# A change to a kernel

A Trainium2 kernel in raw Bass. Each change is traced through the code before it is run; then its result is given, and at the end why.

## The inputs

From the reference program:

~~~python
kernel_name = 'mk_decoder_preln_d2_seqx_r8_6e50c3'
~~~

The reference program's inputs, by name, type and shape:

~~~text
x: float32 [2, 256, 512]
ctx_4096: float32 [2, 512, 512]
L0_attn_wq: float32 [512, 512]
L0_attn_wk: float32 [512, 16]
L0_attn_wv: float32 [512, 16]
L0_attn_wo: float32 [512, 512]
L0_xattn_x1_scale: float32 [1]
L0_xattn_x1_zp: float32 [1]
L0_xattn_x2_scale: float32 [1]
L0_xattn_x2_zp: float32 [1]
L0_ffn_W_base: float32 [512, 512]
L0_ffn_b_base: float32 [512]
L0_ffn_W_router: float32 [8, 512]
L0_ffn_A: float32 [8, 16, 512]
L0_ffn_B: float32 [8, 512, 16]
L1_attn_wq: float32 [512, 512]
L1_attn_bq: float32 [512]
L1_attn_wk: float32 [512, 512]
L1_attn_bk: float32 [512]
L1_attn_wv: float32 [512, 512]
L1_attn_bv: float32 [512]
L1_attn_wl: float32 [512, 512]
L1_attn_bl: float32 [512]
L1_xattn_Wq: float32 [1536, 512]
L1_xattn_Wk: float32 [384, 512]
L1_xattn_Wv: float32 [384, 512]
L1_xattn_Wo: float32 [512, 1536]
L1_ffn_W_org: float32 [512, 512]
L1_ffn_lora_down: float32 [8, 512, 64]
L1_ffn_lora_up: float32 [8, 64, 512]
L1_ffn_lora_keys: float32 [8, 128]
L1_ffn_Wq: float32 [128, 512]
~~~

## The kernel

This version passes the check below. Parts that the changes do not touch are left out, as marked.

~~~python
from contextlib import ExitStack
import math
import concourse.bass as bass
from concourse import mybir
F32 = mybir.dt.float32
F32R = mybir.dt.float32r
BF16 = mybir.dt.bfloat16
ALU = mybir.AluOpType
ACT = mybir.ActivationFunctionType
AX = mybir.AxisListType.X
HEADS1 = "p (t h) -> p h t"
D = 512
B = 2
T = 256
P = 128
NI = T // P
C = D // P
NH, HD = 32, 16
NG = P // 4
KV, GQ, XD = 4, 4, 96
CTX = 512
SX = CTX + T
E0, R0 = 8, 16
E1, R1 = 8, 64
EPS = 1e-5
BIG = 2.0 ** 100
ROUND = 12582912.0
SX_SCALE = 1.0 / math.sqrt(XD)
ITEMS = [("wq0", 4, 512, 0), ("wkv0", 4, 32, 1), ("ctxn0", 4, 512, None), ("ctxn1", 4, 512, None), ("wo0", 4, 512, 2),
         ("wbase", 4, 512, 0), ("wexp", 4, E0 * R0 + E0, 1), ("wexpb", 1, 512, 2),
         ("wq1", 4, 512, 1), ("wk1", 4, 512, 0), ("wv1", 4, 512, 2),
         ("wxk", 4, 384, 0), ("wxv", 4, 384, 1), ("ctxt0", 4, 512, 2), ("ctxt1", 4, 512, 2)]
ITEMS += [(f"{n}{kv}", r, c, (2 + 2 * kv + j) % 3) for kv in range(KV) for j, (n, r, c) in enumerate([("wxq", 4, 384), ("wxo", 3, 512)])]
ITEMS += [("wdown", 4, 512, 1), ("worg", 4, 512, 2), ("wup", 4, 512, 0)]
LOW_ON_VECTOR = ("wq0", "wk1")
ITEM = {name: k for k, (name, _, _, _) in enumerate(ITEMS)}
SCHEDULE = [("norm", 0, 0), ("turn", 0, 0), ("w", "wq0"), ("norm", 0, 1), ("w", "wkv0"), ("consts",), ("qkv0", 0), ("turn", 0, 1), ("qkv0", 1),
            ("ctxq", 0), ("w", "wo0"), ("smax0", 0), ("mrow0", 0),
            ("att0", 0, 1, 0, 8), ("mrow0", 1), ("att0", 0, 1, 8, 9), ("ctxq", 1), ("att0", 1, None, 0, 2), ("last0", 0), ("att0", 1, None, 2, 4), ("out0", 0), ("norm", 1, 0), ("att0", 1, None, 4, 5), ("turn", 1, 0),
            ("quant", 0), ("norm", 2, 0), ("att0", 1, None, 5, 7), ("turn", 2, 0), ("w", "wbase"), ("att0", 1, None, 7, 9),
            ("w", "wexp"), ("last0", 1), ("ffn0a", 0), ("out0", 1), ("w", "wexpb"), ("ffn0b", 0), ("norm", 1, 1), ("turn", 1, 1), ("quant", 1),
            ("norm", 2, 1), ("turn", 2, 1), ("norm", 3, 0), ("ffn0a", 1), ("w", "wq1"), ("turn", 3, 0), ("ffn0b", 1), ("norm", 3, 1),
            ("w", "wk1"), ("w", "wv1"), ("qkv1", 0), ("turn", 3, 1), ("qkv1", 1), ("qk1", 0), ("w", "wxk"), ("qk1", 1), ("soft1", 0), ("w", "wxv"), ("pv1", 0),
            ("soft1", 1), ("w", "ctxt0"), ("out1", 0), ("pv1", 1), ("norm", 4, 0), ("out1", 1), ("kvctx", 0), ("turn", 4, 0), ("norm", 4, 1), ("w", "ctxt1"), ("kvlat", 0),
            ("kvctx", 1), ("w", "wxq0"), ("turn", 4, 1), ("kvlat", 1)]
UNITS4 = [(kv, b) for kv in range(KV) for b in range(B)]
SCHEDULE += [("w", "wxo0")]
for n in range(len(UNITS4) + 2):
    new, now, old = [UNITS4[m] if 0 <= m < len(UNITS4) else None for m in (n, n - 1, n - 2)]
    if new:
        SCHEDULE += [("q4", *new, 0)]
    if old:
        SCHEDULE += [("turn4", *old)]
    if n == len(UNITS4) + 1:
        SCHEDULE += [("turn", 5, 0)]
    if new:
        SCHEDULE += [("q4", *new, 1)]
    if old:
        SCHEDULE += [("out4", *old)]
    if n == len(UNITS4):
        SCHEDULE += [("norm", 5, 0)]
    if n == 0:
        SCHEDULE += [("smax4", *new)]
# ... lines 64 to 70 left out
    if new:
        SCHEDULE += [("mrow4", *new)]
SCHEDULE += [("w", "wup"), ("ffn1a", 0), ("norm", 5, 1), ("ffn1b", 0), ("turn", 5, 1), ("ffn1a", 1), ("ffn1b", 1)]
def program(nc, dram, out, counts, schedule):
    found, total, sems = {}, {}, {}
    ctx = ExitStack()
    def semaphore(kind):
        if kind not in sems:
            sems[kind] = ctx.enter_context(nc.semaphore(kind))
        return sems[kind]
    def ev(kind, *key, by=1):
        total[kind] = total.get(kind, 0) + by
        found[(kind, *key)] = total[kind]
        return semaphore(kind), by
    def on(kind, *key):
        return semaphore(kind), counts.get((kind, *key), 1)
    def so_far(kind):
        return semaphore(kind), total[kind]
    place, banks_of = {}, {}
    def bank(pe, ring, key, *drains):
        n = banks_of.get(id(ring), 0)
        banks_of[id(ring)] = n + 1
        tile, readers = ring[n % len(ring)]
        for reader in readers:
            pe.wait_ge(*on(*reader))
        readers[:] = drains
        place[key] = tile
        return tile
    with ctx:
        def sb(name, shape, dt=F32):
            return ctx.enter_context(nc.sbuf_tensor(name, shape, dt))
        X = sb("X", [P, B * NI, D])
        H = sb("H", [P, NI, D])
        HH = sb("HH", [P, B, C, T], F32R)
        HL = sb("HL", [P, B, C, T], F32R)
        at = (nc.sbuf_base + 31) // 32 * 32
        STK = sb("STK", [P, 16384], F32R)
        ARENA = nc.alloc_sbuf_tensor_at("ARENA", [P, 16384], F32, offset=at)
        STAGE = [sb(f"stage{n}", [P, 2048]) for n in range(2)]
        WH = [sb(f"WH{n}", [P, 2048], F32R) for n in range(3)]
        WL = [sb(f"WL{n}", [P, 2048], F32R) for n in range(3)]
        PTS = sb("PTS", [P, 3072])
        PT = [PTS[:, n * 1536:(n + 1) * 1536] for n in range(2)]
        VX = sb("VX", [P, 5184])
        SG = sb("SG", [P, 2048], F32R)
        ON = sb("ON", [P, 1024])
        KS0 = sb("KS0", [P, B, T], F32R)
        KL0 = sb("KL0", [HD, B, T], F32R)
        V0 = sb("V0", [P, B, NI, 3 * HD])
        ONE0 = sb("ONE0", [P, 3 * HD])
        MT = sb("MT", [NH, T], F32R)
        MX = sb("MX", [P, B, NI, NH])
        NMX = sb("NMX", [P, B, 4, NI * 8])
        ident = sb("ident", [P, P])
        identb = sb("identb", [P, P], BF16)
        onesb = sb("onesb", [P, P], BF16)
        mask_s = sb("mask_s", [P, P], BF16)
        mask_t = sb("mask_t", [P, P], BF16)
        tri = sb("tri", [P, E0, E0])
        stats = sb("stats", [P, NI, 6])
        mv = sb("mv", [P, NI, 2])
        var = sb("var", [P, NI])
        rstd = sb("rstd", [P, NI])
        minushalf = sb("minushalf", [P, NI])
        sc = sb("sc", [P, 16])
        rden = sb("rden", [P, NH])
        rt = sb("rt", [P, NI, 4, E0])
        rc = sb("rc", [P, NI, 2, E0 * E0])
        small = sb("small", [P, 64])
        keys_t = sb("keys_t", [P, E1])
        wqx = sb("wqx", [P, C, P])
        ringA = [(ctx.enter_context(nc.psum_tensor(f"psA{n}", [P, 512], F32)), []) for n in range(5)]
        ringB = [(ctx.enter_context(nc.psum_tensor(f"psB{n}", [P, 512], F32)), []) for n in range(3)]
        def q2n(b):
            return VX[:, b * 1024:(b + 1) * 1024].bitcast(BF16).rearrange("p (c n) -> p c n", c=C)
        def corr(b):
            return VX[:, 2048 + b * 512:2560 + b * 512]
        bias0 = VX[:, 3072:3584]
        def q1t(b):
            return VX[:, 3584 + b * 512:4096 + b * 512].bitcast(BF16).rearrange("p (c t) -> p c t", c=C)
        q1n = VX[:, 4608:5120].bitcast(BF16).rearrange("p (i n) -> p i n", i=NI)
        bias1 = VX[:, 0:2 * D].rearrange("p (n f) -> p n f", n=2)
        bias1v = VX[:, 2 * D:3 * D]
        def hv(b, s):
            o = b * 2048 + s * 1024
            return STK[:, o:o + 1024].rearrange("p (c t) -> p c t", c=C)
        def nat1(n):
            return ARENA[:, 4096 + n * 1024:5120 + n * 1024]
        def tok1(b, n, i):
            o = 6144 + b * 4096 + n * 2048 + i * 1024
            return ARENA[:, o:o + 1024]
        def vnat1(i):
            return PTS[:, 2048 + i * 512:2560 + i * 512]
        def probs1(r):
            return PTS[:, r * 512:(r + 1) * 512]
        def turned1(r):
            return ARENA[:, 14336 + r * 512:14848 + r * 512]
        def val1(b, i):
            o = 2328 + (2 * b + i) * 544
            return VX[:, o:o + 544]
        def heads1(ap):
            return ap.rearrange(HEADS1, t=32)
        def vx(b):
            return VX[:, b * 2328:(b + 1) * 2328].rearrange("p (s k d) -> p s k d", s=6, k=KV)
        def qs0(b):
            return STK[:, b * 8192:(b + 1) * 8192].rearrange("p (h t) -> p h t", h=NH)
        def kx(b, half):
            o = b * 6144 + half * 3072
            return STK[:, o:o + 3072].rearrange("p (k s) -> p k s", k=KV)
        LAG4 = 2
        def slot4(st):
            return PT[st // 3][:, st % 3 * 512:(st % 3 + 1) * 512].rearrange("p (h q) -> p h q", h=2)
        def qx(n, half):
            o = 12288 + (n % 2) * 2048 + half * 1024
            return STK[:, o:o + 1024].rearrange("p (h t) -> p h t", h=GQ)
# ... lines 186 to 190 left out
        def half0(t, g):
            o = HD if g % 2 == 0 else 0
            return t[..., o:o + 2 * HD]
        def item(name):
            _, r, c, slot = ITEMS[ITEM[name]]
            return tuple(w[slot][:, 0:r * c].rearrange("p (r c) -> p r c", r=r) for w in (WH, WL))
        def plain(ap):
            return ap.bitcast(F32)
        last_use = {"wq0": ("p_v0", 1), "wkv0": ("p_v0", 1), "wo0": ("p_y", "out0", 1, 1), "wbase": ("p_y", "ffn0", 1, 1),
                    "wexp": ("p_g0", 1), "wexpb": ("p_y", "ffn0", 1, 1), "wq1": ("p_q1", 1, 0, 1), "wk1": ("p_q1", 1, 1, 1),
                    "wv1": ("p_q1", 1, 2, 1), "wxk": ("p_kx", "kvlat", 1, 2), "wxv": ("p_vx", "kvlat", 1, 1),
# ... lines 202 to 205 left out
        scratch0 = nc.dram_tensor("scratch0", (B, 2, D, T), F32, kind="Internal").ap()
# ... lines 207 to 210 left out
        def _(pe):
            def split_mm(o, sh, sl, mh, ml, first, last):
                pe.matmul(o, sh, mh, start=first, stop=False)
                pe.matmul(o, sh, ml, start=False, stop=False)
                return pe.matmul(o, sl, mh, start=False, stop=last)
            def scores0(pe, b, n):
                if n == 0:
# ... lines 218 to 222 left out
                per = 4 // (i + 1)
                t = bank(pe, ringA, ("s0", b, n), ("m0", b, n))
                tv = t[:, :].rearrange("p (h k) -> p h k", h=per)
                pe.matmul(tv[:, :, i * P:(i + 1) * P], identb[:, :], mask_s[:, :].unsqueeze(1).broadcast_to([P, per, P]),
                          start=True, stop=False, skip_group_check=True)
                for j in range(per):
                    last = pe.matmul(tv[:, j, :], qs0(b)[0:ROWS0, g * per + j, i * P:(i + 1) * P], KS0[0:ROWS0, b, 0:(i + 1) * P],
                                     start=False, stop=True, skip_group_check=True)
                last.then_inc(*ev("p_s0", b, n))
            def scores4(pe, kv, b, n):
                i, h, j = n // 8, n // 2 % 4, n % 2
                if n == 0:
                    pe.wait_ge(*on("q4_low", kv, b, 1))
                    pe.wait_ge(*on("kx_low", "kvlat", b, 2))
                    if kv == KV - 1:
                        pe.wait_ge(*on("d_kxp", "kvlat", 1))
                if n == 6:
                    pe.wait_ge(*on("d_q4p", kv, b))
                t = bank(pe, ringA, ("s4", kv, b, n), ("m4", kv, b, n))
                pe.matmul(t[:, 0:384], qx(2 * kv + b, 0)[0:XD, h, i * P:(i + 1) * P], kx(b, 0)[0:XD, kv, j * 384:(j + 1) * 384],
                          start=True, stop=True).then_inc(*ev("p_s4", kv, b, n))
            def values0(pe, b, g):
                pt = PT[g % 2]
                q, e = divmod(g, 2)
                pe.wait_ge(*on("e0", b, g, 2))
                if e == 0:
                    bank(pe, ringB, ("o0", b, q), ("normed0", b, q))
                t = place[("o0", b, q)]
                for at, now, late in ((0, half0(V0[:, b, 0, :], g), half0(V0[:, b, 1, :], g)), (T, half0(ONE0, g), half0(ONE0, g))):
                    for h in range(4):
                        pe.matmul(t[32 * h:32 * h + 32, at:at + T], now, pt[:, h * T:(h + 1) * T],
                                  start=e == 0 and at == 0, stop=False, skip_group_check=True)
                    for h in range(4):
                        last = pe.matmul(t[32 * h:32 * h + 32, at + P:at + T], late, pt[:, 4 * T + h * P:4 * T + (h + 1) * P],
                                         start=False, stop=True, skip_group_check=True)
                last.then_inc(*ev("p_o0", b, g))
            pe.wait_ge(*on("ident"))
            for step in schedule:
                what, *k = step
                if what == "turn":
                    s, b = k
                    for i in range(NI):
                        pe.wait_ge(*on("h", s, b, i))
                        if s == 1:
                            t = bank(pe, ringA, ("hT", s, b, i), ("q1T", b, i))
                            tv = t[:, 0:256].bitcast(BF16)
                            for c in range(C):
                                last = pe.transpose(tv[:, c * P:(c + 1) * P], q1n[:, i, c * P:(c + 1) * P], identb[:, :])
                        else:
                            t = bank(pe, ringA, ("hT", s, b, i), ("h_low", s, b, i))
# ... lines 273 to 275 left out
                elif what == "qkv0":
# ... lines 277 to 298 left out
                    last.then_inc(*ev("p_v0", b))
                elif what == "smax0":
                    b, = k
                    for n in range(24):
                        scores0(pe, b, n)
                elif what == "mrow0":
                    b, = k
                    pe.wait_ge(*on("m0", b, 23))
                    t = bank(pe, ringA, ("mr0", b), ("mrow0", b))
                    for i in range(NI):
                        last = pe.transpose(t[0:NH, i * P:(i + 1) * P], MX[:, b, i, :], ident[:, :])
                    last.then_inc(*ev("p_mr0", b))
                elif what == "att0":
                    b, other, g0, g1 = k
                    pe.wait_ge(*on(f"d_m0_{b}"))
                    pe.wait_ge(*on("v0_out", b))
                    for g in range(g0, g1):
                        if g < NH // 4:
                            if other is not None:
                                for n in range(3 * g, 3 * g + 3):
                                    scores0(pe, other, n)
                            for j in range(2):
                                t = bank(pe, ringA, ("t0", b, g, j), ("e0", b, g, j))
                                tv = t[:, :].rearrange("p (h q) -> p h q", h=2)
                                pe.matmul(tv[:, :, 0:P], identb[:, :], mask_t[:, :].unsqueeze(1).broadcast_to([P, 2, P]),
                                          start=True, stop=False, skip_group_check=True)
                                pe.matmul(tv, KS0[0:ROWS0, b, 0:P], qs0(b)[0:ROWS0, g * 4 + j * 2:g * 4 + j * 2 + 2, :],
                                          start=False, stop=True, skip_group_check=True).then_inc(*ev("p_t0", b, g, j))
                            t = bank(pe, ringA, ("t0", b, g, 2), ("e0", b, g, 2))
                            tv = t[:, :].rearrange("p (h q) -> p h q", h=4)
                            pe.matmul(tv, identb[:, :], mask_t[:, :].unsqueeze(1).broadcast_to([P, 4, P]),
                                      start=True, stop=False, skip_group_check=True)
                            pe.matmul(tv, KS0[0:ROWS0, b, P:T], qs0(b)[0:ROWS0, g * 4:g * 4 + 4, P:T],
                                      start=False, stop=True, skip_group_check=True).then_inc(*ev("p_t0", b, g, 2))
                        if g >= 1:
                            values0(pe, b, g - 1)
                elif what == "out0":
                    b, = k
                    pe.wait_ge(*on("split", "wo0"))
                    wh, wl = item("wo0")
                    pe.wait_ge(*on("ot0_low", b, C - 1))
                    for i in range(NI):
                        t = bank(pe, ringA, ("y", "out0", b, i), ("x", "out0", b, i))
                        for c in range(C):
                            last = split_mm(t[:, :], HH[:, b, c, i * P:(i + 1) * P], HL[:, b, c, i * P:(i + 1) * P],
                                            wh[:, c, :], wl[:, c, :], c == 0, c == C - 1)
                        last.then_inc(*ev("p_y", "out0", b, i))
                elif what == "quant":
                    b, = k
                    pe.wait_ge(*on("q2", b))
                    t = bank(pe, ringA, ("cs", b), ("corr", b))
                    for c in range(C):
                        last = pe.matmul(t[:, :], onesb[:, :], q2n(b)[:, c, :], start=c == 0, stop=c == C - 1)
                    last.then_inc(*ev("p_cs", b))
                    for i in range(NI):
                        pe.wait_ge(*on("q1T", b, i))
                        t = bank(pe, ringA, ("y", "quant", b, i), ("x1t", b, i))
                        for c in range(C):
                            last = pe.matmul(t[:, :], q1t(b)[:, c, i * P:(i + 1) * P], q2n(b)[:, c, :], start=c == 0, stop=c == C - 1)
                        last.then_inc(*ev("p_y", "quant", b, i))
                elif what == "ffn0a":
# ... lines 360 to 362 left out
                    wh, wl = item("wexp")
                    t = bank(pe, ringA, ("g0", b), ("hw", b, NI - 1))
                    n = E0 * R0 + E0
                    for i in range(NI):
# ... lines 367 to 372 left out
                    for i in range(NI):
                        t = bank(pe, ringB, ("y", "ffn0", b, i), ("x", "ffn0", b, i))
                        for c in range(C):
                            split_mm(t[:, :], HH[:, b, c, i * P:(i + 1) * P], HL[:, b, c, i * P:(i + 1) * P],
                                     wh[:, c, :], wl[:, c, :], c == 0, False)
                elif what == "ffn0b":
                    b, = k
# ... lines 380 to 387 left out
                    for i in range(NI):
                        split_mm(place[("y", "ffn0", b, i)][:, :], sgh[:, 0, i * P:(i + 1) * P], sgh[:, 1, i * P:(i + 1) * P], wh[:, 0, :], wl[:, 0, :],
                                 False, True).then_inc(*ev("p_y", "ffn0", b, i))
                elif what == "qkv1":
                    b, = k
# ... lines 393 to 405 left out
                elif what == "qk1":
# ... lines 407 to 412 left out
                    for r0 in (0, 2):
                        for i in range(NI):
                            q, key = heads1(tok1(b, 0, i)), heads1(tok1(b, 1, i))
                            for g in range(8):
                                for c in range(4):
                                    for r in (r0, r0 + 1):
                                        rows, token = slice(32 * r, 32 * r + HD), c * 8 + g
                                        last = pe.matmul(place[("s1", b, r)][32 * c:32 * c + 32, (i * 8 + g) * 32:(i * 8 + g) * 32 + 32],
                                                         q[rows, :, token], key[rows, :, token], start=True, stop=True, skip_group_check=True)
                        last.then_inc(*ev("p_s1", b, r0))
                elif what == "pv1":
# ... lines 424 to 426 left out
                    for r0 in (0, 2):
# ... lines 428 to 430 left out
                        for i in range(NI):
                            v = heads1(val1(b, i))
                            for g in range(8):
                                for r in (r0, r0 + 1):
                                    for c in range(4):
                                        rows, at = slice(32 * c, 32 * c + 32), i * 8 + g
                                        last = pe.matmul(place[("s1", b, c)][32 * r:32 * r + 32, at * 17:at * 17 + 17],
                                                         turned1(r)[rows, at * 32:at * 32 + 32], v[rows, :, r * 8 + g], start=True, stop=True, skip_group_check=True)
                    last.then_inc(*ev("p_o1", b))
                elif what in ("kvctx", "kvlat"):
# ... lines 441 to 485 left out
                elif what == "att4":
                    kv, b, other, h0, h1 = k
                    n = 2 * kv + b
                    if h0 == 0:
# ... lines 490 to 494 left out
                    def values4(s):
                        hp, st = divmod(s, 6)
                        pt = slot4(st)
                        pe.wait_ge(*on("e4", kv, b, s))
                        for i in range(NI):
                            for j in range(2):
                                h = 2 * hp + j
                                last = pe.matmul(place[("o4", kv, b, i)][:, h * (XD + 1):(h + 1) * (XD + 1)], pt[:, j, i * P:(i + 1) * P], vx(b)[:, st, kv, :],
                                                 start=s == 0 and j == 0, stop=st == 5, skip_group_check=True)
                        last.then_inc(*ev("p_o4", kv, b, s))
                    for s in range(3 * h0, 3 * h1):
# ... lines 506 to 508 left out
                        o = t[:, :].rearrange("p (h q) -> p h q", h=2)
                        pe.matmul(o, kx(b, 0)[0:XD + 1, kv, ks], qx(n, 0)[0:XD + 1, 2 * hp:2 * hp + 2, :], start=True, stop=False)
                        pe.matmul(o, kx(b, 0)[0:XD, kv, ks], qx(n, 1)[0:XD, 2 * hp:2 * hp + 2, :], start=False, stop=False)
                        pe.matmul(o, kx(b, 1)[0:XD, kv, ks], qx(n, 0)[0:XD, 2 * hp:2 * hp + 2, :], start=False, stop=True).then_inc(*ev("p_t4", kv, b, s))
                        if other:
                            for m in range((4 * s + 2) // 3, (4 * s + 6) // 3):
                                scores4(pe, *other, m)
                        if s >= LAG4:
                            values4(s - LAG4)
# ... lines 518 to 539 left out
                elif what == "ffn1a":
# ... lines 541 to 548 left out
                    t = bank(pe, ringA, ("cs1", b), ("cexp", b))
                    pe.matmul(t[0:1, 0:E1], small[:, 36:37], keys_t[:, :], start=True, stop=True).then_inc(*ev("p_cs1", b))
                    pe.wait_ge(*on("split", "wdown"))
                    wh, wl = item("wdown")
# ... lines 553 to 583 left out
        def _(act):
            def high0(act, b, c):
                act.wait_ge(*on("p_v0", b))
                act.wait_ge(*on("normed0", b, c))
                act.activation(HH[:, b, c, :], on0, ACT.Copy).then_inc(*ev("ot0_high", b, c))
            for step in schedule:
# ... lines 590 to 621 left out
                elif what == "mrow0":
                    b, = k
                    act.wait_ge(*on("p_mr0", b))
                    if b:
                        act.wait_ge(*on("d_m0_0"))
                    act.activation(MT[:, :], place[("mr0", b)][0:NH, 0:T], ACT.Copy, scale=-1.0).then_inc(*ev("mrow0", b))
                elif what == "att0":
                    b, other, g0, g1 = k
                    for g in range(g0, g1):
# ... lines 631 to 636 left out
                        for j in range(3):
                            act.wait_ge(*on("p_t0", b, g, j))
                            act.activation(PT[g % 2][:, j * 512:(j + 1) * 512], place[("t0", b, g, j)][:, :], ACT.Exp,
                                           scale=0.25).then_inc(*ev("e0", b, g, j))
                        if g in (3, 5, 7):
                            high0(act, b, (g - 3) // 2)
# ... lines 643 to 727 left out
        def _(dve):
            def link(ins):
                ins.then_inc(*ev("v_step"))
                dve.wait_ge(semaphore("v_step"), total["v_step"])
            def maxima0(dve, b, n):
                i, g = (0, n) if n < 8 else (1, n - 8)
                per = 4 // (i + 1)
                dve.wait_ge(*on("p_s0", b, n))
                dve.tensor_reduce(MX[:, b, i, g * per:(g + 1) * per], place[("s0", b, n)][:, :].rearrange("p (h k) -> p h k", h=per),
                                  AX, ALU.max).then_inc(*ev("m0", b, n))
            def normed0(dve, b, c):
                dve.wait_ge(*on("p_o0", b, 2 * c + 1))
                if b or c:
                    dve.wait_ge(*so_far("normed0"))
                    dve.wait_ge(*so_far("ot0_low"))
                t = place[("o0", b, c)]
                link(dve.reciprocal(rsum0, t[:, T:2 * T]))
                dve.tensor_tensor(out=on0, in0=t[:, 0:T], in1=rsum0, op=ALU.mult).then_inc(*ev("normed0", b, c))
            def low0(dve, b, c):
                dve.wait_ge(*on("ot0_high", b, c))
                low(HL[:, b, c, :], on0, HH[:, b, c, :], ("ot0_low", b, c))
            def maxima4(dve, kv, b, n0, n1):
                if n0 == 0 and (kv or b):
                    dve.wait_ge(*on("p_mr4", *UNITS4[2 * kv + b - 1]))
                for n in range(n0, n1):
                    dve.wait_ge(*on("p_s4", kv, b, n))
                    dve.tensor_reduce(small[:, n:n + 1], place[("s4", kv, b, n)][:, 0:384], AX, ALU.max).then_inc(*ev("m4", kv, b, n))
                if n1 == 16:
                    dve.wait_ge(*on("m4", kv, b, 15))
                    dve.tensor_reduce(small[:, 16:24], small[:, 0:16].rearrange("p (g j) -> p g j", j=2), AX, ALU.max).then_inc(*ev("m4s", kv, b))
            def low(o, t, high, key):
                dve.tensor_tensor(out=o, in0=t, in1=plain(high), op=ALU.subtract).then_inc(*ev(*key))
# ... lines 760 to 776 left out
            for step in schedule:
# ... lines 778 to 785 left out
                elif what == "norm":
# ... lines 787 to 796 left out
                    link(last)
                    dve.tensor_scalar(var[:, :], mv[:, :, 1], EPS, None, ALU.add).then_inc(*ev("var", s, b))
                    dve.wait_ge(*on("rstd", s, b))
                    for i in range(NI):
# ... lines 801 to 815 left out
                elif what == "turn":
                    s, b = k
                    if s != 1:
# ... lines 819 to 826 left out
                        if s == 5:
                            link(dve.tensor_tensor(out=small[:, 32:36], in0=small[:, 24:28], in1=small[:, 28:32], op=ALU.add))
                            dve.tensor_scalar(small[:, 32:36], small[:, 32:36], 1.0 / T, None, ALU.mult).then_inc(*ev("mean", b))
                elif what == "qkv0":
                    b, = k
# ... lines 832 to 856 left out
                elif what == "out0":
                    b, = k
                    for i in range(NI):
                        dve.wait_ge(*on("p_y", "out0", b, i))
                        x = X[:, 2 * b + i, :]
                        dve.tensor_tensor(out=x, in0=place[("y", "out0", b, i)][:, :], in1=x, op=ALU.add).then_inc(*ev("x", "out0", b, i))
                    dve.wait_ge(*on("x", "out0", b, NI - 1))
                elif what == "ctxq":
                    b, = k
# ... lines 866 to 886 left out
                elif what == "ffn0a":
# ... lines 888 to 896 left out
                    for i in range(NI):
# ... lines 898 to 902 left out
                        dve.tensor_tensor(out=gt, in0=other, in1=own, op=ALU.is_gt)
                        link(dve.tensor_tensor(out=eq, in0=other, in1=own, op=ALU.is_equal))
                        dve.wait_ge(*on("consts"))
                        link(dve.tensor_tensor(out=eq, in0=eq, in1=tri[:, :, :], op=ALU.mult))
                        link(dve.tensor_tensor(out=gt, in0=gt, in1=eq, op=ALU.add))
                        link(dve.tensor_reduce(rt[:, i, 2, :], gt, AX, ALU.add))
                        link(dve.tensor_scalar(rt[:, i, 2, :], rt[:, i, 2, :], 2.0, None, ALU.is_lt))
                        link(dve.tensor_tensor(out=rt[:, i, 3, :], in0=rt[:, i, 2, :], in1=ex, op=ALU.mult))
                        link(dve.tensor_reduce(small[:, 10 + i:11 + i], rt[:, i, 3, :], AX, ALU.add))
                        link(dve.reciprocal(small[:, 12 + i:13 + i], small[:, 10 + i:11 + i]))
                        link(dve.tensor_scalar(rt[:, i, 3, :], rt[:, i, 3, :], small[:, 12 + i:13 + i], 2.0, ALU.mult, ALU.mult))
                        dve.tensor_tensor(out=ON[:, i * D:i * D + P].rearrange("p (e r) -> p e r", e=E0),
                                          in0=tv[:, i, 0:E0 * R0].rearrange("p (e r) -> p e r", e=E0),
                                          in1=rt[:, i, 3, :].unsqueeze(2).broadcast_to([P, E0, R0]), op=ALU.mult).then_inc(*ev("hw", b, i))
                elif what == "ffn0b":
                    b, = k
# ... lines 919 to 928 left out
                elif what == "qkv1":
                    b, = k
                    if b == 0:
                        dve.wait_ge(*on("p_t0", 1, 7, 2))
                        for n in range(2):
                            dve.memset(nat1(n).rearrange("p (h x) -> p h x", x=32)[:, :, HD:32], 0.0)
# ... lines 935 to 954 left out
                elif what == "soft1":
                    b, = k
                    def top(r):
                        dve.wait_ge(*on("p_s1", b, r // 2 * 2))
                        dve.tensor_reduce(NMX[:, b, r, :], place[("s1", b, r)][:, :].rearrange("p (g k) -> p g k", k=32),
                                          AX, ALU.max, negate=True).then_inc(*ev("top1", b, r))
                    def sub(r):
                        dve.wait_ge(*on("top1", b, r))
                        if b:
                            dve.wait_ge(*on("turned1", 0, r))
                        dve.tensor_tensor(out=probs1(r).rearrange("p (g k) -> p g k", k=32), in0=place[("s1", b, r)][:, :].rearrange("p (g k) -> p g k", k=32),
                                          in1=NMX[:, b, r, :].unsqueeze(2).broadcast_to([P, NI * 8, 32]), op=ALU.add).then_inc(*ev("sub1", b, r))
                    def turned(r):
                        dve.wait_ge(*on("e1", b, r))
                        if b:
                            dve.wait_ge(*on("p_o1", 0))
                        dve.transpose(turned1(r), probs1(r)).then_inc(*ev("turned1", b, r))
# ... lines 972 to 983 left out
                elif what == "out1":
# ... lines 985 to 991 left out
                    for c in range(4):
                        dve.tensor_tensor(out=ON[:, :].rearrange("p (i d t) -> p i t d", i=NI, d=HD)[:, :, c * 8:c * 8 + 8, :],
                                          in0=views[c][:, :, 0:HD].rearrange("p (i g) d -> p i g d", i=NI),
                                          in1=sums[:, c, :].rearrange("p (i g) -> p i g", i=NI).unsqueeze(3).broadcast_to([P, NI, 8, HD]),
                                          op=ALU.mult).then_inc(*ev("normed1", b, c))
                    dve.wait_ge(*on("normed1", b, 3))
# ... lines 998 to 1021 left out
                elif what == "att4":
                    kv, b, other, h0, h1 = k
                    if other:
                        maxima4(dve, *other, 4 * h0, 4 * h1)
                    for i in range(NI if h1 == GQ else 0):
                        dve.wait_ge(*on("p_o4", kv, b, 11))
                        tv = place[("o4", kv, b, i)][:, 0:GQ * (XD + 1)].rearrange("p (h d) -> p h d", h=GQ)
                        if kv or b or i:
                            dve.wait_ge(*so_far("on4"))
                        link(dve.reciprocal(rden[:, 4 * i:4 * i + 4], tv[:, :, XD]))
                        if kv or b:
                            dve.wait_ge(*on("p_ot4", *UNITS4[2 * kv + b - 1], i))
                        dve.tensor_tensor(out=ON[:, i * 384:(i + 1) * 384].rearrange("p (h d) -> p h d", h=GQ), in0=tv[:, :, 0:XD],
                                          in1=rden[:, 4 * i:4 * i + 4].unsqueeze(2).broadcast_to([P, GQ, XD]), op=ALU.mult).then_inc(*ev("on4", kv, b, i))
                elif what == "turn4":
                    kv, b = k
# ... lines 1038 to 1048 left out
                elif what == "ffn1a":
# ... lines 1050 to 1053 left out
                    link(dve.tensor_reduce(small[0:1, 40:41], place[("cs1", b)][0:1, 0:E1], AX, ALU.max))
                    dve.tensor_scalar(small[0:1, 41:42], small[0:1, 40:41], -1.0 / math.sqrt(128.0), None, ALU.mult).then_inc(*ev("cmax", b))
                    dve.wait_ge(*on("cexp", b))
                    link(dve.tensor_reduce(small[0:1, 42:43], small[0:1, 48:56], AX, ALU.add))
                    link(dve.reciprocal(small[0:1, 43:44], small[0:1, 42:43]))
                    link(dve.tensor_scalar(small[0:1, 56:64], small[0:1, 48:56], small[0:1, 43:44], None, ALU.mult))
                    dve.tensor_copy(expand[0:1, :].rearrange("p (e r) -> p e r", e=E1), small[0:1, 56:64].unsqueeze(2).broadcast_to([1, E1, R1])).then_inc(*ev("coef", b))
                    dve.wait_ge(*on("p_cc", b))
                    dve.tensor_copy(small[:, 44:48], place[("cc", b)][:, 0:4]).then_inc(*ev("cc", b))
# ... lines 1063 to 1077 left out
        def _(pool):
            def load(n):
                if n >= len(ITEMS):
                    return
                name, r, c, _ = ITEMS[n]
                if n >= 2:
                    before, _, _, slot = ITEMS[n - 2]
                    pool.wait_ge(*(on("q2", int(before[-1])) if slot is None else on("split_v" if before in LOW_ON_VECTOR else "split", before)))
                pool.dma_start(STAGE[n % 2][:, 0:r * c].rearrange("p (r c) -> p r c", r=r),
                               dram[name].rearrange("(r p) c -> p r c", p=P)).then_inc(*ev(f"d_stage{n % 2}", name, by=16))
            load(0)
            load(1)
            pool.memset(ident[:, :], 0.0).then_inc(*ev("zeros"))
            pool.wait_ge(*on("zeros"))
            pool.affine_select(out=ident[:, :], in_=ident[:, :], compare_op=ALU.not_equal, fill=1.0, base=0, pattern=[[-1, P]],
                               channel_multiplier=1).then_inc(*ev("ident"))
            pool.memset(minushalf[:, :], -0.5).then_inc(*ev("minushalf"))
            pool.wait_ge(*on("minushalf"))
            loaded = 2
            for step in schedule:
                what, *k = step
                if what == "consts":
                    pool.memset(identb[:, :], 0.0)
                    pool.memset(mask_s[:, :], 0.0)
                    pool.memset(mask_t[:, :], 0.0)
                    pool.memset(tri[:, :, :], 1.0).then_inc(*ev("flat"))
                    pool.wait_ge(*on("flat"))
                    pool.affine_select(out=identb[:, :], in_=identb[:, :], compare_op=ALU.not_equal, fill=1.0, base=0, pattern=[[-1, P]], channel_multiplier=1)
                    pool.affine_select(out=mask_s[:, :], in_=mask_s[:, :], compare_op=ALU.is_ge, fill=-BIG, base=0, pattern=[[-1, P]], channel_multiplier=1)
                    pool.affine_select(out=mask_t[:, :], in_=mask_t[:, :], compare_op=ALU.is_ge, fill=-BIG, base=0, pattern=[[1, P]], channel_multiplier=-1)
                    pool.affine_select(out=tri[:, :, :], in_=tri[:, :, :], compare_op=ALU.is_gt, fill=0.0, base=0,
                                       pattern=[[1, E0], [-1, E0]], channel_multiplier=0).then_inc(*ev("consts"))
                elif what == "w":
                    name, = k
                    n = ITEM[name]
                    _, r, c, slot = ITEMS[n]
                    while loaded <= n:
                        load(loaded)
                        loaded += 1
                    before = [m for m in range(n) if ITEMS[m][3] == slot]
                    if before:
                        pool.wait_ge(*on(*last_use[ITEMS[before[-1]][0]]))
                    if name not in LOW_ON_VECTOR:
                        pool.wait_ge(*on("split_high", name))
                        pool.tensor_tensor(out=WL[slot][:, 0:r * c], in0=STAGE[n % 2][:, 0:r * c], in1=plain(WH[slot][:, 0:r * c]),
                                           op=ALU.subtract).then_inc(*ev("split", name))
                    while loaded <= min(n + 2, len(ITEMS) - 1):
                        load(loaded)
                        loaded += 1
                elif what == "kvlat" and k[0] == 1:
                    pool.wait_ge(*on("p_s1", 1, 2))
                    pool.wait_ge(*so_far("rstd"))
                    pool.wait_ge(*on("consts"))
                    pool.wait_ge(*on("d_kxp", "kvlat", 1))
                    for b in range(B):
                        pool.memset(plain(kx(b, 0)[XD:XD + 1, :, :]), 1.0).then_inc(*ev("kx_ones"))
                        pool.wait_ge(*so_far("kx_ones"))
                elif what == "turn" and k[0] == 3:
                    _, b = k
                    pool.wait_ge(*on("p_t0", 1, 7, 2))
                    pool.wait_ge(*on("h_low", 3, b, NI - 1))
                    for s, full in enumerate((HH, HL)):
                        for c in range(4):
                            ins = pool.tensor_copy(hv(b, s).rearrange("p c (i r t) -> p (c i) r t", i=NI, r=4)[:, :, c, :].rearrange("p n (r g) -> p n r g", r=4),
                                                   plain(full[:, b, :, :]).rearrange("p c (i r t) -> p (c i) r t", i=NI, r=4)[:, :, :, c * 8:c * 8 + 8])
                    ins.then_inc(*ev("hv", b))
                elif what == "qkv1":
                    b, = k
                    pool.wait_ge(*on("d_bias1"))
                    for i in range(NI):
                        pool.wait_ge(*on("vflat1", b, i))
                        pool.tensor_tensor(out=vnat1(i), in0=vnat1(i), in1=bias1v, op=ALU.add).then_inc(*ev("vnat1", b, i))
                elif what == "norm":
                    s, b = k
                    pool.wait_ge(*on("var", s, b))
                    pool.tensor_tensor(out=rstd[:, :], in0=var[:, :], in1=minushalf[:, :], op=ALU.pow).then_inc(*ev("rstd", s, b))
        @block.sync
        def _(sp):
            sp.dma_start(X[:, 0:2, :], dram["x"][0:T, :].rearrange("(i p) d -> p i d", p=P)).then_inc(*ev("d_x0", by=16))
            sp.dma_start(sc[:, 0:4], dram["scales"].partition_broadcast(P)).then_inc(*ev("d_sc", by=16))
            sp.dma_start(X[:, 2:4, :], dram["x"][T:2 * T, :].rearrange("(i p) d -> p i d", p=P)).then_inc(*ev("d_x1", by=16))
            sp.dma_start(bias0, dram["bias0"].partition_broadcast(P)).then_inc(*ev("d_bias0", by=16))
            sp.dma_start(keys_t[:, :], dram["keys"]).then_inc(*ev("d_mix", by=16))
            sp.dma_start(wqx[:, :, :], dram["wqx"].rearrange("(c p) k -> p c k", p=P)).then_inc(*ev("d_mix", by=16))
            sp.wait_ge(*on("consts_v"))
            sp.dma_start(plain(STK[4 * HD:ROWS0, :]).rearrange("p (n t) -> p n t", t=T), plain(MT[0:1, :]).unsqueeze(1).broadcast_to([1, B * NH, T])
                         ).then_inc(*ev("d_zero0", by=16))
            for step in schedule:
                what, *k = step
                if what == "qkv0":
                    b, = k
                    sp.wait_ge(*on("q0_high", b, 1))
                    sp.wait_ge(*on("q0_low", b, 1))
                    sp.dma_start(scratch0[b].rearrange("s (m p) t -> p s m t", p=P), plain(SG[:, :]).rearrange("p (s m t) -> p s m t", s=2, m=C)
                                 ).then_inc(*ev(f"d_w0_{b}", by=16))
                    sp.wait_ge(*on("k0_low", b))
                    sp.dma_start(plain(KS0[HD:2 * HD, b, :]), plain(KS0[0:HD, b, :])).then_inc(*ev(f"d_k0_{b}", by=16))
# ... lines 1175 to 1177 left out
                    for row, half in enumerate((0, 1, 0, 1)):
                        sp.dma_start(plain(qs0(b)[row * HD:(row + 1) * HD, :, :]), scratch0[b, half].rearrange("(h d) t -> d h t", d=HD)
                                     ).then_inc(*ev(f"d_q0_{b}", by=16))
                elif what == "mrow0":
                    b, = k
                    sp.wait_ge(*on("mrow0", b))
                    sp.dma_start(plain(qs0(b)[4 * HD:ROWS0, :, :]), plain(MT[:, :])).then_inc(*ev(f"d_m0_{b}", by=16))
                elif what == "quant" and k[0] == 1:
# ... lines 1186 to 1219 left out
def kernel(**inputs):
    import numpy as np
    def packed(w):
        heads = w.reshape(D, 4, XD)
        return np.concatenate([np.concatenate([heads[:, m], heads[:, 3, 32 * m:32 * m + 32]], axis=1) for m in range(3)], axis=1)
# ... lines 1225 to 1227 left out
    t = {
        "x": a["x"].reshape(B * T, D), "wq0": a["L0_attn_wq"], "wo0": a["L0_attn_wo"].reshape(C, 2, 4, HD, D).transpose(0, 2, 1, 3, 4).reshape(D, D),
        "wkv0": np.concatenate([a["L0_attn_wk"], a["L0_attn_wv"]], axis=1),
        "ctxn0": a["ctx_4096"][0], "ctxn1": a["ctx_4096"][1], "ctxt0": a["ctx_4096"][0].T, "ctxt1": a["ctx_4096"][1].T,
# ... lines 1232 to 1234 left out
        "wexpb": a["L0_ffn_B"].transpose(0, 2, 1).reshape(E0 * R0, D),
        "wq1": a["L1_attn_wq"].T, "wk1": a["L1_attn_wk"].T, "wv1": a["L1_attn_wv"].T.reshape(D, NH, HD).transpose(0, 2, 1).reshape(D, D),
        "biases1": np.concatenate([a["L1_attn_bq"], a["L1_attn_bk"], a["L1_attn_bv"].reshape(NH, HD).T.reshape(D)]),
        "wxk": packed(a["L1_xattn_Wk"].T), "wxv": a["L1_xattn_Wv"].T,
        "worg": a["L1_ffn_W_org"].T, "wdown": a["L1_ffn_lora_down"].transpose(1, 0, 2).reshape(D, E1 * R1),
# ... lines 1240 to 1245 left out
    def build(counts):
        nc = bacc.Bacc("TRN2", target_bir_lowering=False, num_devices=1, dynamic_dma_scratch_size=8192)
        dram = {k: nc.dram_tensor(f"in_{k}", arrays[f"in_{k}"].shape, mybir.dt.from_np(arrays[f"in_{k}"].dtype), kind="ExternalInput").ap() for k in t}
        out = nc.dram_tensor("out_0", (B * T, D), F32, kind="ExternalOutput").ap()
        return nc, program(nc, dram, out, counts, SCHEDULE)
# ... lines 1251 to 1255 left out
~~~

## The check

Each version is built for the chip and then run in the instruction-level simulator with its race detector on. The run must end, and the outputs must be finite and agree with the reference within bounds. A version can fail by a data race, a semaphore race, a deadlock, NaN or inf, wrong values, a read of memory that it has not written, or a refusal by the build. The simulator fills memory that was never written with NaN and refuses most reads of bytes that still belong to an earlier tile. The race detector takes semaphore waits and drains, with what follows from them, as order. Queue order serves between TensorE's matmuls and transposes, except in the row-tile case below; on another engine it does not order a compute instruction's write after an earlier compute instruction's read, whatever the distance. It also counts as data races, when nothing orders them, two engines on one PSUM bank and 32-partition quadrant, reads included; two matmuls from different row tiles of one tiling mode into one bank and quadrant; and two Pool instructions in which different Q7 cores both read or both write the same 16 partitions, the cores being counted from each operand's start partition. A wait on an engine's compute instruction covers its earlier compute instructions. Most reads of SBUF or PSUM bytes last written under another tensor's name are refused, padding included.

## Change 1, to the kernel above

~~~diff
--- before.py
+++ after.py
@@ -125,7 +125,6 @@
         identb = sb("identb", [P, P], BF16)
         onesb = sb("onesb", [P, P], BF16)
         mask_s = sb("mask_s", [P, P], BF16)
-        mask_t = sb("mask_t", [P, P], BF16)
         tri = sb("tri", [P, E0, E0])
         stats = sb("stats", [P, NI, 6])
         mv = sb("mv", [P, NI, 2])
@@ -244,7 +243,7 @@
             def values0(pe, b, g):
                 pt = PT[g % 2]
                 q, e = divmod(g, 2)
-                pe.wait_ge(*on("e0", b, g, 2))
+                pe.wait_ge(*on("causal0", b, g))
                 if e == 0:
                     bank(pe, ringB, ("o0", b, q), ("normed0", b, q))
                 t = place[("o0", b, q)]
@@ -320,16 +319,12 @@
                             for j in range(2):
                                 t = bank(pe, ringA, ("t0", b, g, j), ("e0", b, g, j))
                                 tv = t[:, :].rearrange("p (h q) -> p h q", h=2)
-                                pe.matmul(tv[:, :, 0:P], identb[:, :], mask_t[:, :].unsqueeze(1).broadcast_to([P, 2, P]),
-                                          start=True, stop=False, skip_group_check=True)
                                 pe.matmul(tv, KS0[0:ROWS0, b, 0:P], qs0(b)[0:ROWS0, g * 4 + j * 2:g * 4 + j * 2 + 2, :],
-                                          start=False, stop=True, skip_group_check=True).then_inc(*ev("p_t0", b, g, j))
+                                          start=True, stop=True).then_inc(*ev("p_t0", b, g, j))
                             t = bank(pe, ringA, ("t0", b, g, 2), ("e0", b, g, 2))
                             tv = t[:, :].rearrange("p (h q) -> p h q", h=4)
-                            pe.matmul(tv, identb[:, :], mask_t[:, :].unsqueeze(1).broadcast_to([P, 4, P]),
-                                      start=True, stop=False, skip_group_check=True)
                             pe.matmul(tv, KS0[0:ROWS0, b, P:T], qs0(b)[0:ROWS0, g * 4:g * 4 + 4, P:T],
-                                      start=False, stop=True, skip_group_check=True).then_inc(*ev("p_t0", b, g, 2))
+                                      start=True, stop=True).then_inc(*ev("p_t0", b, g, 2))
                         if g >= 1:
                             values0(pe, b, g - 1)
                 elif what == "out0":
@@ -1099,12 +1094,10 @@
                 if what == "consts":
                     pool.memset(identb[:, :], 0.0)
                     pool.memset(mask_s[:, :], 0.0)
-                    pool.memset(mask_t[:, :], 0.0)
                     pool.memset(tri[:, :, :], 1.0).then_inc(*ev("flat"))
                     pool.wait_ge(*on("flat"))
                     pool.affine_select(out=identb[:, :], in_=identb[:, :], compare_op=ALU.not_equal, fill=1.0, base=0, pattern=[[-1, P]], channel_multiplier=1)
                     pool.affine_select(out=mask_s[:, :], in_=mask_s[:, :], compare_op=ALU.is_ge, fill=-BIG, base=0, pattern=[[-1, P]], channel_multiplier=1)
-                    pool.affine_select(out=mask_t[:, :], in_=mask_t[:, :], compare_op=ALU.is_ge, fill=-BIG, base=0, pattern=[[1, P]], channel_multiplier=-1)
                     pool.affine_select(out=tri[:, :, :], in_=tri[:, :, :], compare_op=ALU.is_gt, fill=0.0, base=0,
                                        pattern=[[1, E0], [-1, E0]], channel_multiplier=0).then_inc(*ev("consts"))
                 elif what == "w":
@@ -1147,6 +1140,16 @@
                     for i in range(NI):
                         pool.wait_ge(*on("vflat1", b, i))
                         pool.tensor_tensor(out=vnat1(i), in0=vnat1(i), in1=bias1v, op=ALU.add).then_inc(*ev("vnat1", b, i))
+                elif what == "att0":
+                    b, other, g0, g1 = k
+                    for g in range(g0, min(g1, NH // 4)):
+                        first = PT[g % 2][:, 0:4 * T].rearrange("p (h q) -> p h q", h=4)[:, :, 0:P]
+                        second = PT[g % 2][:, 4 * T:4 * T + 4 * P].rearrange("p (h q) -> p h q", h=4)
+                        pool.wait_ge(*on("e0", b, g, 1))
+                        pool.affine_select(out=first, in_=first, compare_op=ALU.is_ge, fill=0.0, base=0, pattern=[[0, 4], [1, P]], channel_multiplier=-1)
+                        pool.wait_ge(*on("e0", b, g, 2))
+                        pool.affine_select(out=second, in_=second, compare_op=ALU.is_ge, fill=0.0, base=0, pattern=[[0, 4], [1, P]],
+                                           channel_multiplier=-1).then_inc(*ev("causal0", b, g))
                 elif what == "norm":
                     s, b = k
                     pool.wait_ge(*on("var", s, b))
~~~

### Trace

1. The hunks, in the diff's order.
 - `mask_t` (SBUF [P, P] BF16) is removed.
 - `values0` waits on a new semaphore `causal0` (b, g) instead of `e0` (b, g, 2).
 - In PE `att0`, the mask matmuls into the ringA banks of `("t0", b, g, j)` go. The score matmul becomes the only one, with `start=True, stop=True`.
 - In `consts`, the memset and `affine_select` of `mask_t` go.
 - Pool gains an `att0` branch with two `affine_select`s per g on `PT[g % 2]`. They wait on `e0` and increment `causal0`.

2. Removal of `mask_t`. The printed readers were the two mask matmuls, and both are gone. The printed writers were the memset and the select, also gone. `consts` is still incremented by the `tri` select, and `flat` by the `tri` memset. Left-out lines could name `mask_t`, and nothing printed shows that. SBUF shrinks.

3. Does the lone score matmul still start its bank correctly? For j = 0 and 1, `tv` is [P, 2, 256], all 512 columns. For j = 2, `qs0(b)[..., g*4:g*4+4, P:T]` gives 4 × 128 = 512 columns. `start=True` clears the has-written bits of the bank and overwrites, which the Trainium skill's PSUM page states for a first matmul. Every column is written, so no stale data stays.

4. Is the new mask the same function? The output partition is the key and the column is the query.
 - `first` takes `PT[:, 0:1024]` as 4 heads × 256 queries and keeps columns 0:128. The select value is q − p ≥ 0, with pattern `[[0, 4], [1, P]]` and multiplier −1. Entries with key > query become 0.
 - Queries 128..255 against keys 0..127 are untouched, which is right.
 - `second` is columns 1024:1536, holding queries 128..255 against keys 128..255. The diagonal condition is the same.
 - The exponent of a masked score can now exceed 1, since the maxima in `MX` come from the masked scores. It would need a gap of about 88 after the 0.25 scale to become inf. The input scale is not printed.

5. Operands. `PT` is fp32 SBUF over all 128 partitions, which is legal memory for Pool; no PSUM is touched. The bytes are written by ACT: `PT[g % 2][:, j * 512:(j + 1) * 512]` for j = 0, 1, 2, under the same tensor `PTS`. The wait on `e0` (b, g, 1) precedes `first`, which spans j = 0 and 1, and ACT's wait value covers the earlier j = 0. The wait on `e0` (b, g, 2) precedes `second`. Every access starts at partition 0, so each Q7 core keeps its own 16 partitions.

6. Is the PE read ordered after both selects? The increment sits on `second`; the check counts a wait on an engine's compute instruction as covering its earlier compute instructions, so `first` is included. The reuse of `PT[g % 2]` by ACT two groups later is guarded in lines 631 to 636, which are left out. If that guard is on `p_o0`, it now follows `causal0` too.

7. Can Pool reach its `att0` step in time? Previously Pool had no work at `att0`. Now `pe.wait_ge(*on("causal0", b, g))` makes PE depend on Pool's place in its queue. The earlier Pool steps are traced by hand.
 - `loaded = 2` at the start; items 0 and 1 are in the two stages.
 - `("w", "wq0")`, n = 0: the tail loop runs to item 2, and load(2) waits on `split_v` of wq0. `loaded` is 3.
 - `("w", "wkv0")`, n = 1: the tail runs to item 3, and load(3) waits on `split` of wkv0. `loaded` is 4.
 - `consts` has no such wait.
 - `("w", "wo0")`, n = 4: `while loaded <= n` runs load(4). The item two before is `ITEMS[2]`, `ctxn0`, whose slot is None, so the wait is `on("q2", 0)`. `("ctxq", 0)` stands just before in the schedule, so this can be met.
 - Slot 2 has no earlier user, and the WL subtraction for wo0 runs after `split_high`.
 - The tail `while loaded <= min(n + 2, ...)` then runs load(5) and load(6). For load(5), `ITEMS[3]` is `ctxn1` with slot None, so the line is `pool.wait_ge(*on("q2", 1))`.

8. Where does `q2` for batch 1 come from? The schedule after `("w", "wo0")` reads `smax0 0`, `mrow0 0`, `("att0", 0, 1, 0, 8)`, `mrow0 1`, `("att0", 0, 1, 8, 9)`, `("ctxq", 1)`. The lines of `ctxq` that increment `q2` are left out. Printed Pool has no `ctxq` branch, and the DVE has one, so the increment falls to the DVE or to ACT at `("ctxq", 1)`. Both engines must first pass `("att0", 0, 1, 0, 8)`.

9. Can ACT and DVE pass that step while Pool sits at load(5)?
 - PE: at g = 0 it issues `scores0(pe, 1, 0..2)` and t0 for g = 0. At g = 1 it issues scores 3..5, t0 for g = 1, then `values0(pe, 0, 0)`. That waits on `causal0` (0, 0), whose only writer is Pool's `att0`. PE stops there, and `p_o0` is never incremented.
 - ACT: `if g in (3, 5, 7): high0(...)` waits on `normed0` (0, 0). That needs `dve.wait_ge(*on("p_o0", b, 2 * c + 1))`, that is `p_o0` (0, 1). Before that, `p_t0` (0, 2, 0) is also never issued, so ACT stops at g = 2 at the latest.
 - DVE: its `att0` body is left out. Its batch 1 maxima need `p_s0` (1, 6) and later, which PE has not issued, and `normed0` needs `p_o0`. The `mrow0 1` step also needs all 24 maxima. No printed route takes DVE to `("ctxq", 1)` with this work undone.

10. The cycle is closed. Pool waits in load(5) for `q2` (1). `q2` (1) waits for DVE or ACT to finish `att0`. They wait for PE's `p_s0`, `p_t0` and `p_o0`. PE waits for `causal0` (0, 0). `causal0` waits for Pool to pass load(5). Could the semaphore value be met early by another increment? `q2` is keyed per batch and Pool needs its value for batch 1, so batch 0 does not meet it.

11. Remaining places. The second half, `("att0", 1, None, ...)`, is never reached. Had the first passed, Pool's `norm` steps would stand between its pieces in schedule order; no further conclusion is needed.

12. Weighing. The mask algebra, operands and PSUM groups hold, and no race is met before PE's stop. The cycle at load(5) is met on every schedule, because each wait is on a fixed queue position. An unseen point is which engine increments `q2`, and both candidates are blocked. The forecast is a hang in the first `att0` of batch 0.

Verdict before the run: it deadlocks (chance of passing: 4 in 100).

### Result

The version deadlocked.

~~~text
DeadlockException: Deadlock detected!
simulate(): machine quiescent with 52 timeline(s) still parked — deadlock:
  core 0 I-430: parked on SemWait { wait: SyncWait { sync_type: semaphore, id: 125, ant_name: Some("causal0"), wait_mode: sem_ge_imm, wait_value: Some(1), wait_reg: None }, receive_overhead_ns: 29 }
  core 0 I-4866: parked on SemWait { wait: SyncWait { sync_type: semaphore, id: 126, ant_name: Some("p_o0"), wait_mode: sem_ge_imm, wait_value: Some(1), wait_reg: None }, receive_overhead_ns: 4 }
  core 0 I-5762: parked on SemWait { wait: SyncWait { sync_type: semaphore, id: 116, ant_name: Some("p_s0"), wait_mode: sem_ge_imm, wait_value: Some(31), wait_reg: None }, receive_overhead_ns: 7 }
[cut]
~~~

## Trying a fix

Steps 7 to 10 found this: `causal0` at 1 is PE's wait for group (0, 0), `p_s0` at 31 is score (1, 6), and `p_o0` at 1 likely ACT's reuse guard; the rest is cut. Pool must reach `att0` before load(5), so `("w", "wo0")` belongs after `("ctxq", 1)`.

~~~diff
--- before.py
+++ after.py
@@ -36,6 +36,6 @@
 ITEM = {name: k for k, (name, _, _, _) in enumerate(ITEMS)}
 SCHEDULE = [("norm", 0, 0), ("turn", 0, 0), ("w", "wq0"), ("norm", 0, 1), ("w", "wkv0"), ("consts",), ("qkv0", 0), ("turn", 0, 1), ("qkv0", 1),
-            ("ctxq", 0), ("w", "wo0"), ("smax0", 0), ("mrow0", 0),
-            ("att0", 0, 1, 0, 8), ("mrow0", 1), ("att0", 0, 1, 8, 9), ("ctxq", 1), ("att0", 1, None, 0, 2), ("last0", 0), ("att0", 1, None, 2, 4), ("out0", 0), ("norm", 1, 0), ("att0", 1, None, 4, 5), ("turn", 1, 0),
+            ("ctxq", 0), ("smax0", 0), ("mrow0", 0),
+            ("att0", 0, 1, 0, 8), ("mrow0", 1), ("att0", 0, 1, 8, 9), ("ctxq", 1), ("w", "wo0"), ("att0", 1, None, 0, 2), ("last0", 0), ("att0", 1, None, 2, 4), ("out0", 0), ("norm", 1, 0), ("att0", 1, None, 4, 5), ("turn", 1, 0),
             ("quant", 0), ("norm", 2, 0), ("att0", 1, None, 5, 7), ("turn", 2, 0), ("w", "wbase"), ("att0", 1, None, 7, 9),
             ("w", "wexp"), ("last0", 1), ("ffn0a", 0), ("out0", 1), ("w", "wexpb"), ("ffn0b", 0), ("norm", 1, 1), ("turn", 1, 1), ("quant", 1),
~~~

Pool now finishes every batch 0 select before it waits for `q2` (1), and `("out0", 0)`, the first reader of `wo0`, still stands later. Stage and weight slots keep their item order, and later Pool steps wait on work placed earlier. The risks are left-out guards of `PTS`, a left-out use of the old step position, and the overflow of a masked exponent before the select, which the deadlock hid. Chance of passing: 82 in 100.

The patched version passed the check.

The pass confirms that the cycle at load(5) is gone, with the selects and `causal0` kept; the patched version was not run on a chip. The patch cures the fault. It moves Pool's load and split of `wo0` behind batch 0's selects. "Pool must reach `att0` before load(5)" is too strong: `("ctxq", 1)` ahead of `("w", "wo0")` would break the cycle too, provided that its left-out lines need nothing from `att0`. The `p_o0` guard was guessed, since its lines are left out. The printed messages do not show Pool's own wait for `q2`, which comes from the code of `load`.

## Why change 1 failed

The rule comes from the code: queues run in order, so a wait ahead of new work must not need anything that the new work releases. Before the change, no printed line of `att0` for batch 0 needed anything that Pool issues after load(5): `values0` waited on the scalar engine's `e0`, and the masks came from `consts`. A chip would hang too; the Trainium skill's page on debugging hangs names unsatisfiable semaphore waits as a cause.

The trace in hindsight. The forecast was right, and by the right cause; steps 7 to 10 decided it, and they hold.

Step 8, "the increment falls to the DVE or to ACT", rested on left-out lines, as did the `PT` guard in step 6. The pass of the patched version agrees with `q2` of batch 1 coming from `("ctxq", 1)`, but does not show which engine increments it.

The doubt in step 4 about large masked exponents is settled for the check's inputs only: the patched version keeps those selects and passed.

To carry over. When work that another engine must wait for is moved onto a queue, list each wait that queue passes before the new work, and check that none needs, directly or through the other queues, what the new work releases.
